# A change to a kernel

A Trainium2 kernel in raw Bass. Each change is traced through the code before it is run; then its result is given, and at the end why.

## The inputs

From the reference program:

~~~python
kernel_name = 'mk_cond_resid_d4_seqx_r8_0c6b38'
~~~

The reference program's inputs, by name, type and shape:

~~~text
x: float32 [32, 32, 256]
itok_B_0_7: int32 [32]
fside_8xS_0: float32 [8, 32]
itok_B_1_198: int32 [32]
itok_Bx257_0_4111: int32 [32, 257]
itok_B_37_3939: int32 [32]
itok_B_0_6: int32 [32]
L0_cond_weights: float32 [8, 32, 32]
L1_cond_weights: float32 [200, 32, 32]
L2_cond_Wq: float32 [256, 256]
L2_cond_Wk: float32 [128, 256]
L2_cond_Wv: float32 [128, 256]
L2_cond_Wo: float32 [256, 256]
L2_cond_q_norm_scale: float32 [32]
L2_cond_k_norm_scale: float32 [32]
L2_cond_k_blocks: float32 [4112, 4, 16, 32]
L2_cond_v_blocks: float32 [4112, 4, 16, 32]
L3_cond_W: float32 [256, 256]
L3_cond_A: float32 [8, 16, 256]
L3_cond_Bm: float32 [8, 256, 16]
L3_cond_scalings: float32 [8]
~~~

## The kernel

This version passes the check below. Parts that the changes do not touch are left out, as marked.

~~~python
import concourse.bass as bass
from concourse import mybir
from contextlib import ExitStack
import numpy as np
B, T, D = 32, 32, 256
TOK = B * T
NT = TOK // 128
BT = 128 // T
S0, S1 = 8, 200
H, G, HD = 8, 4, 32
BLK, WIN, NBLK = 16, 128, 257
NPOOL = 16 * NBLK
# ... lines 13 to 21 stand in the diff
EPS = 1e-6
BIG = float(2.0 ** 100)
MAGIC = 1.5 * 2.0 ** 23
TWO_PI_HI = 6.28125
TWO_PI_LO = float(2 * np.pi - 6.28125)
# ... lines 27 to 33 stand in the diff
    for name, n in table:
# ... lines 35 to 39 left out
def constants():
    p = np.arange(128)
# ... lines 42 to 50 stand in the diff
    v["half"] = (p % 2)[:, None]
# ... lines 52 to 57 left out
    v["inv_freq"] = np.repeat(inv[None].astype(np.float32), 128, 0)
# ... lines 59 to 65 stand in the diff
    c = np.arange(NKEY)
# ... lines 67 to 70 left out
def build(nc, x, index_rows, fside, table, w0, w1, wqkvT_in, woT_in, norm_scales, kblocks, vblocks, w3T_in,
          aT_in, bT_in, scaling_rows, const_a, const_b, out):
    f32, bf16, i32 = mybir.dt.float32, mybir.dt.bfloat16, mybir.dt.int32
    ALU, ACT, AX = mybir.AluOpType, mybir.ActivationFunctionType, mybir.AxisListType
# ... lines 75 to 81 stand in the diff
    with ctx:
        def sb(name, shape, dt=f32):
            return ctx.enter_context(nc.sbuf_tensor(name, shape, dt))
        def sem(name):
            return ctx.enter_context(nc.semaphore(name))
        ca = sb("ca", [128, WA])
        cb = sb("cb", [128, WB])
        def A_(name):
            return ca[:, AT_A[name][0]:AT_A[name][1]]
        def B_(name):
            return cb[:, AT_B[name][0]:AT_B[name][1]]
        ident = B_("ident")
# ... lines 94 to 101 stand in the diff
        rblk = sb("rblk", [128, RT])
# ... lines 103 to 109 left out
        wlive = sb("wlive", [128, 8])
        dead = sb("dead", [128, 8])
        hot = sb("hot", [S0, B])
        bias_all = sb("bias_all", [128, NT, BT])
        bias = sb("bias", [128, NT])
# ... lines 115 to 119 left out
        rope_c = sb("rope_c", [128, 2 * NT, HD])
# ... lines 121 to 127 stand in the diff
        w0_sb = sb("w0_sb", [128, 2, 32])
# ... lines 129 to 136 stand in the diff
        abT = sb("abT", [128, 512])
        sq_a = sb("sq_a", [128, NT // 2, 384])
        ra = sb("ra", [128, 2, 12, HD])
# ... lines 140 to 154 stand in the diff
        xT = kt[:, 0:2048].rearrange("p (c t) -> p c t", c=2)
# ... lines 156 to 163 left out
        rrow = vflat[:, 3456:3456 + NR]
        rtmp = eq[:, 0:RT * B].rearrange("p (j b) -> p j b", j=RT)
        pick4 = eq[:, 512:640].rearrange("p (v n b) -> p v n b", v=4, b=BT)
        pick0 = vflat[:, 3584:5632].rearrange("p (k n) -> p k n", k=2)
# ... lines 168 to 178 stand in the diff
        P = P_.rearrange("p (k g c) -> p k g c", k=3, g=2)
        PT_, at = carve(at, 2 * 512)
# ... lines 181 to 190 stand in the diff
        oT = sb("oT", [128, 2, 128])
# ... lines 192 to 194 left out
        bank = [ctx.enter_context(nc.psum_tensor(f"bank{i}", [128, 512], f32)) for i in range(8)]
        s_vec = sem("s_vec")
# ... lines 197 to 202 left out
        s_w3 = sem("s_w3")
        s_g1 = sem("s_g1")
        s_rt = sem("s_rt")
        s_wt = sem("s_wt")
# ... lines 207 to 213 stand in the diff
        v_column = sem("v_column")
# ... lines 215 to 219 left out
        v_oh = sem("v_oh")
        v_keep = sem("v_keep")
        v_x1 = sem("v_x1")
# ... lines 223 to 232 stand in the diff
        v_max = sem("v_max")
# ... lines 234 to 236 left out
        v_xam = sem("v_xam")
# ... lines 238 to 251 stand in the diff
        a_trig = sem("a_trig")
        a_wrow = sem("a_wrow")
# ... lines 254 to 256 left out
        a_z = sem("a_z")
        a_dist = sem("a_dist")
        a_qt = sem("a_qt")
        a_t1 = sem("a_t1")
# ... lines 261 to 265 left out
        p_l1 = sem("p_l1")
# ... lines 267 to 270 left out
        p_t1 = sem("p_t1")
# ... lines 272 to 279 left out
        PICK_BANK = [0, 1]
        L0_BANK = [3, 4]
        L1_BANK = [5, 6]
        XT_BANK = [7, 2]
        Z_BANK = [4, 5, 6]
        QT_BANK = [0, 1]
        T1_BANK = [2, 3, 7, 4, 5, 6]
        S_BANK = [0, 1, 2]
        PT_BANK = [3, 4]
# ... lines 289 to 291 left out
        def adapter_bank(n):
# ... lines 293 to 313 stand in the diff
            sp.dma_start(vec_i[:, :, :], index_rows.partition_broadcast(128)).then_inc(s_vec, 16)
            sp.dma_start(ca[:, :], const_a).then_inc(s_ca, 16)
            sp.dma_start(w0_sb[:, :, :], w0.rearrange("(k s) c d -> (s c) k d", k=2)).then_inc(s_w0, 16)
            sp.dma_start(fside_sb[:, :, :], fside.rearrange("s (a d) -> s a d", a=1).broadcast_to([S0, BT, HD]))\
# ... lines 318 to 323 stand in the diff
            sp.dma_start(scal[:, :], scaling_rows).then_inc(s_small, 16)
# ... lines 325 to 331 stand in the diff
                sp.dma_start(out_rows[:, n, :], xs[:, n, :]).then_inc(s_out, 16)
            sp.wait_ge(s_out, 16 * NT)
        @block.gpsimd
        def _(pool):
# ... lines 336 to 369 stand in the diff
            for n in range(NT):
                pool.wait_ge(a_qt, n + 1)
                if n >= NQB:
                    pool.wait_ge(p_s, BT * (n - NQB + 1))
                for g in range(G):
                    src = QT[:, BT * n:BT * n + BT, :]
                    pool.tensor_tensor(QB[:, n % NQB, :, g // 2, 64 * (g % 2):64 * (g % 2) + 64], src,
                                       A_("batch_in_tile")[:, g:g + 1].unsqueeze(2).broadcast_to([128, BT, 2 * T]),
                                       ALU.mult).then_inc(g_qb, 1)
                if n < NT - 1:
                    for b in range(BT * (n + 1), BT * (n + 2)):
# ... lines 381 to 386 stand in the diff
            for n in range(NT):
# ... lines 388 to 392 left out
                    .then_inc(a_perm, 4)
# ... lines 394 to 400 stand in the diff
                                     bank[XT_BANK[n % 2]][:, 0:256].rearrange("p (c t) -> p c t", c=2),
                                     ACT.Copy).then_inc(a_xt, 1)
# ... lines 403 to 415 stand in the diff
                act.wait_ge(p_qt, n + 1)
                src = bank[QT_BANK[n % 2]][:, 0:256].rearrange("p (h b t) -> p b h t", h=2, b=BT)
                dst = QT[:, BT * n:BT * n + BT, :].rearrange("p b (h t) -> p b h t", h=2)
                nc.scalar.activation(dst, src, ACT.Copy).then_inc(a_qt, 1)
            def root(m):
# ... lines 421 to 435 stand in the diff
                    root(n // 2 - 2)
                act.wait_ge(p_z, n + 1)
                z = bank[Z_BANK[n % 3]]
                nc.scalar.activation(squares(n, 1), z[:, 0:384].unsqueeze(1), ACT.Square).then_inc(a_sq, 1)
# ... lines 440 to 451 stand in the diff
                    act.wait_ge(g_mask, b - 1)
                nc.scalar.activation(dist[:, b % 2, :], B_("distance"), ACT.Square, bias=mid[:, 3, b:b + 1])\
                    .then_inc(a_dist, 1)
# ... lines 455 to 468 stand in the diff
                act.wait_ge(p_t1, k + 1)
                nc.scalar.activation(t1_dst(k), t1_src(k), ACT.Copy).then_inc(a_t1, 1)
                if k >= BLK and k % 2 == 0:
                    distances((k - BLK) // 2)
            def pt_out(b):
# ... lines 474 to 476 left out
                nc.scalar.activation(PT[0:HK, b % 2, :], bank[PT_BANK[b % 2]][0:HK, :], ACT.Copy).then_inc(a_pt, 1)
# ... lines 478 to 504 left out
        def _(dve):
            V = nc.vector
            chain = [0]
            def link(ins):
                chain[0] += 1
                ins.then_inc(v_chain, 1)
                dve.wait_ge(v_chain, chain[0])
            def blocks_of(dst, src):
                link(V.tensor_scalar(dst, src, (1.0 - BLK) / 2, 1.0 / BLK, ALU.add, ALU.mult))
                link(V.tensor_scalar(dst, dst, MAGIC, None, ALU.add))
                link(V.tensor_scalar(dst, dst, MAGIC, None, ALU.subtract))
# ... lines 516 to 544 stand in the diff
            link(V.scalar_tensor_tensor(wkv[:, 1:2], wkv[:, 2:3], float(-BLK), wkv[:, 0:1], ALU.mult, ALU.add))
            link(V.tensor_tensor(wkv[:, 3:4], wkv[:, 2:3], A_("half"), ALU.add))
# ... lines 547 to 552 stand in the diff
                                src.unsqueeze(2).broadcast_to([128, 4, BT, 32]),
                                A_("batch_in_tile").unsqueeze(1).unsqueeze(3).broadcast_to([128, 4, BT, 32]),
                                ALU.mult).then_inc(v_bd, 1)
# ... lines 556 to 559 left out
            link(V.tensor_scalar(tok[:, 0, :], tokv[:, 2, :], A_("channel"), None, ALU.add))
            blocks_of(tok[:, 2, :], tok[:, 0, :])
# ... lines 562 to 567 stand in the diff
            link(V.tensor_reduce(bias[:, :], bias_all[:, :, :], AX.X, ALU.add))
# ... lines 569 to 573 left out
            def add_mix0(g):
                dve.wait_ge(p_l0, g + 1)
                for n in (2 * g, 2 * g + 1):
                    V.scalar_tensor_tensor(xs[:, n, :], bank[L0_BANK[g % 2]][:, 256 * (n % 2):256 * (n % 2) + 256],
                                           bias[:, n:n + 1], xs[:, n, :], ALU.add, ALU.add).then_inc(v_x1, 1)
            def add_mix1(g):
                dve.wait_ge(p_l1, g + 1)
                V.tensor_tensor(xs[:, 2 * g:2 * g + 2, :],
# ... lines 582 to 593 stand in the diff
            V.tensor_copy(rblk[0:RP[0], 0:2], rblk_i[0:RP[0], 0:2])
# ... lines 595 to 600 stand in the diff
                                 A_("inv_freq").unsqueeze(1).broadcast_to([128, 2 * NT, 16]), ALU.mult))
            for k in range(2):
                turned = V.tensor_scalar(turn[:, k, :, :], ang[:, :, :], float(1 / (2 * np.pi)), 0.25 * k,
# ... lines 604 to 607 left out
            dve.wait_ge(a_wrow, 3)
            eq3 = eq.rearrange("p (j q) -> p j q", j=8)
            for j in range(8):
                struck = V.scalar_tensor_tensor(eq3[:, j, :], wrow[:, 128 * j:128 * j + 128], wblk[:, j:j + 1],
                                                B_("later"), ALU.is_equal, ALU.mult, accum_out=dead[:, j:j + 1])
# ... lines 613 to 626 stand in the diff
            link(reduced)
            link(V.scalar_tensor_tensor(red[:, :, :, :], turn[:, :, :, :], -TWO_PI_LO, red[:, :, :, :],
                                        ALU.mult, ALU.add))
# ... lines 630 to 645 stand in the diff
                scaled = V.tensor_scalar(nscale[:, k, :], nscale[:, k, :], 1.0, factor * float(HD) ** 0.5,
# ... lines 647 to 650 left out
            for k in range(2):
                t = slice(NT * k, NT * k + NT)
                for f, (dst, sc) in enumerate(((rope_s, nsign), (rope_c, nscale))):
                    last = V.tensor_tensor(
# ... lines 655 to 659 left out
            def sum_squares(m):
# ... lines 661 to 676 stand in the diff
                if m >= 1:
                    dve.wait_ge(v_rope, 2 * m)
# ... lines 679 to 684 left out
                                              table[:, u, :].unsqueeze(2).broadcast_to([128, 2, G, HD]), ALU.mult)
# ... lines 686 to 696 stand in the diff
                                rb[:, :, :, :].rearrange(half_turn, k=2)[:, :, ::-1, :], ALU.add)
# ... lines 698 to 704 left out
                rotated.then_inc(v_rope, 1)
# ... lines 706 to 720 stand in the diff
# ... lines 721 to 725 left out
            def add_attention(n):
                dve.wait_ge(p_y, n + 1)
                V.tensor_tensor(xs[:, n, :], tail_bank(n)[:, 0:256], xs[:, n, :], ALU.add).then_inc(v_x3, 1)
# ... lines 729 to 734 left out
            def add_last(n):
                dve.wait_ge(p_h, n + 1)
                V.tensor_tensor(xs[:, n, :], tail_bank(n)[:, 0:256], xs[:, n, :], ALU.add).then_inc(v_fin, 1)
            for i in range(B + 7):
                if i < B:
                    dve.wait_ge(p_s, i + 1)
                    dve.wait_ge(g_mask, i + 1)
                    if i >= 3:
# ... lines 743 to 749 stand in the diff
                if i < B and i % 2 == 0:
# ... lines 751 to 753 left out
                    V.tensor_copy(V2[0:HK, i % 4:i % 4 + 2, :],
                                  bank[V2_BANK][0:HK, :].rearrange("p (b n) -> p b n", b=2)).then_inc(v_v2, 1)
# ... lines 756 to 764 left out
        def _(pe):
# ... lines 766 to 770 left out
            for h in range(2):
# ... lines 772 to 777 left out
                last.then_inc(p_pick, 1)
            pe.wait_ge(v_hot, 1)
            M(bank[2][:, 0:B], fside_sb[:, :, :].rearrange("s a d -> s (a d)"), hot[:, :], start=True, stop=True)\
                .then_inc(p_bias, 1)
            def spread_block_numbers():
                pe.wait_ge(s_cb, 16)
                pe.wait_ge(v_blk, 2)
# ... lines 785 to 791 stand in the diff
                for g in range(4):
# ... lines 793 to 797 left out
                    else:
# ... lines 799 to 811 stand in the diff
# ... lines 812 to 816 left out
                for c in range(2):
                    last = M(bank[XT_BANK[n % 2]][:, 256 + 128 * c:384 + 128 * c], half(xs, c, n),
                             perm[:, n, :], start=True, stop=True, is_transpose=True)
                last.then_inc(p_xt, 1)
            def queries(n):
                pe.wait_ge(v_rope, 2 * (n // 2) + 1)
                if n >= 2:
                    pe.wait_ge(a_qt, n - 1)
                for h in range(2):
                    last = X(bank[QT_BANK[n % 2]][:, 128 * h:128 * h + 128],
                             qr[:, n, 128 * h:128 * h + 128], ident)
                last.then_inc(p_qt, 1)
# ... lines 829 to 848 stand in the diff
# ... lines 849 to 851 left out
                for c in range(2):
# ... lines 853 to 882 stand in the diff
                n = b // BT
                if b % BT == 0:
                    pe.wait_ge(g_qb, G * (n + 1))
                z = bank[S_BANK[b % 3]][:, 0:2 * NKEY].rearrange("p (g c) -> p g c", g=2)
                for g in range(2):
                    last = M(z[:, g, :], QB[:, n % NQB, b % BT, g, :], KT[:, b, :], start=True, stop=True)
                last.then_inc(p_s, 1)
# ... lines 890 to 906 left out
            def weigh(b):
# ... lines 908 to 911 left out
                for c in range(2):
                    for g in range(G):
                        last = M(bank[O_BANK][32 * g:32 * g + 32, 64 * (b % BT):64 * (b % BT) + 64],
# ... lines 915 to 917 left out
# ... lines 918 to 923 stand in the diff
                for h in range(2):
                    last = M(tail_bank(n)[:, 0:256], oT[:, h, :], woT[:, h, :], start=(h == 0), stop=(h == 1))
                last.then_inc(p_y, 1)
            def turn_x3(n):
                pe.wait_ge(v_x3, n + 1)
                for c in range(2):
                    last = X(tail_bank(n)[:, 128 * c:128 * c + 128], half(xs, c, n), ident)
                last.then_inc(p_x3t, 1)
# ... lines 932 to 937 left out
            def adapter_out(n):
# ... lines 939 to 943 left out
                M(tail_bank(n)[:, 0:256], xam[:, :], abT[:, 256:512], start=False, stop=True).then_inc(p_h, 1)
            pe.wait_ge(v_mask, 1)
# ... lines 946 to 952 stand in the diff
# ... lines 953 to 972 left out
        args.append(nc.dram_tensor(name, a.shape, _mybir.dt.from_np(a.dtype), kind="ExternalInput").ap())
# ... lines 974 to 997 left out
~~~

## The check

Each version is built for the chip and then run in the instruction-level simulator with its race detector on. The run must end, and the outputs must be finite and agree with the reference within bounds. A version can fail by a data race, a semaphore race, a deadlock, NaN or inf, wrong values, a read of memory that it has not written, or a refusal by the build. The simulator fills memory that was never written with NaN and refuses most reads of bytes that still belong to an earlier tile. The race detector takes semaphore waits and drains, with what follows from them, as order. Queue order serves between TensorE's matmuls and transposes, except in the row-tile case below; on another engine it does not order a compute instruction's write after an earlier compute instruction's read, whatever the distance. It also counts as data races, when nothing orders them, two engines on one PSUM bank and 32-partition quadrant, reads included; two matmuls from different row tiles of one tiling mode into one bank and quadrant; and two Pool instructions in which different Q7 cores both read or both write the same 16 partitions, the cores being counted from each operand's start partition. A wait on an engine's compute instruction covers its earlier compute instructions. Most reads of SBUF or PSUM bytes last written under another tensor's name are refused, padding included.

## Change 1, to the kernel above

~~~diff
--- before.py
+++ after.py
@@ -13,9 +13,9 @@
 NSLOT = (WIN - 1 + T + BLK - 2) // BLK + 1
 NKEY = NSLOT * BLK
 HK = NKEY // 2
-BR = 128 // NSLOT
-RT = (B + BR - 1) // BR
-RP = [min(BR, B - j * BR) * NSLOT for j in range(RT)]
+RT = 3
+RP = [112, 112, 128]
+RO = [0, 112, 224]
 NR = B * NSLOT
 NA, RANK = 8, 16
 SCALE = 256.0 ** -0.5
@@ -27,7 +27,7 @@
 PI_SAFE = 3.1415925
 COLS_A = [("batch_in_tile", BT), ("channel", 1), ("read_batch", RT * B), ("slot", RT), ("read_row", RT),
           ("write_batch", B), ("half", 1), ("write_row", 1), ("offset", 8), ("code", 1), ("adapter", 1),
-          ("index", 1), ("inv_freq", 16), ("half_sign", 32), ("subject", 2), ("same_channel", 32), ("other_parity", 2)]
+          ("index", 1), ("inv_freq", 16), ("half_sign", 32), ("subject", 2), ("same_channel", 32)]
 COLS_B = [("ident", 128), ("iota", 128), ("later", 128), ("distance", NKEY)]
 def columns(table):
     at, out = 0, {}
@@ -42,9 +42,10 @@
     v = {}
     v["batch_in_tile"] = (p[:, None] // T == np.arange(BT)[None]).astype(np.float32)
     v["channel"] = (p % 32)[:, None]
-    rb = np.arange(RT)[None] * BR + p[:, None] // NSLOT
+    row = np.array(RO)[None] + p[:, None]
+    rb = row // NSLOT
     v["read_batch"] = (rb[:, :, None] == np.arange(B)[None, None]).reshape(128, -1)
-    v["slot"] = np.repeat((p % NSLOT)[:, None], RT, 1)
+    v["slot"] = row % NSLOT
     v["read_row"] = rb * NBLK
     wb = (p % 64) // 2
     v["write_batch"] = wb[:, None] == np.arange(B)[None]
@@ -59,7 +60,6 @@
     v["half_sign"] = np.repeat(np.where(np.arange(32) < 16, 1.0, -1.0)[None], 128, 0)
     v["subject"] = p[:, None] // 32 + 4 * np.arange(2)[None]
     v["same_channel"] = (p[:, None] % 32) == np.arange(32)[None]
-    v["other_parity"] = np.where((p // 64)[:, None] == np.arange(2)[None], 0.0, -100000.0)
     v["ident"] = p[:, None] == p[None]
     v["iota"] = np.repeat(p[None], 128, 0)
     v["later"] = (p[None] > p[:, None]) & (p[None] // 64 == p[:, None] // 64)
@@ -75,7 +75,6 @@
     x_rows = x.rearrange("(n b) t d -> (b t) n d", b=BT)
     out_rows = out.rearrange("(n b) t d -> (b t) n d", b=BT)
     table_rows = table.rearrange("b (n o) -> (b n) o", o=1)
-    w1_rows = w1.rearrange("s c d -> (s c) d")
     k_rows = kblocks.rearrange("n g o d -> n (g o d)")
     v_rows = vblocks.rearrange("n g o d -> n (g o d)")
     ctx = ExitStack()
@@ -94,8 +93,6 @@
         vec_i = sb("vec_i", [128, 4, B], i32)
         vec = sb("vec", [128, 4, B])
         tokv = sb("tokv", [128, 4, NT])
-        idx1f = sb("idx1f", [128, NT])
-        idx1 = sb("idx1", [128, NT], i32)
         rkv = sb("rkv", [128, 4, RT])
         ridx = sb("ridx", [128, RT], i32)
         rblk_i = sb("rblk_i", [128, RT], i32)
@@ -121,7 +118,7 @@
         rope_s = sb("rope_s", [128, 2 * NT, HD])
         dist = sb("dist", [128, 2, NKEY])
         mid = sb("mid", [128, 4, B])
-        kept = dist[0:BLK, :, :].rearrange("p k c -> p (k c)")
+        kept = dist[:, :, :].rearrange("p k c -> p (k c)")
         fside_sb = sb("fside_sb", [S0, BT, HD])
         scal = sb("scal", [128, 1])
         amask = sb("amask", [128, B])
@@ -129,8 +126,8 @@
         subj = sb("subj", [128, 2, B])
         wg = sb("wg", [128, NT, 32])
         xs = sb("xs", [128, NT, D])
-        kz = sb("kz", [128, RT, BLK * 128])
-        early = kz[:, :, :].rearrange("p j n -> p (j n)")
+        diag = sb("diag", [128, RT, BLK, 32])
+        early = sb("early", [128, 2048])
         bd = early[:, 0:2048].rearrange("p (m n q) -> p m n q", m=2, n=NT)
         wqkvT = sb("wqkvT", [128, 2, 512])
         w3T = sb("w3T", [128, 2, D])
@@ -140,15 +137,14 @@
         rb = sb("rb", [128, 2, 12, HD])
         ss = sb("ss", [128, 3, NT, 12])
         eps = sb("eps", [128, 1])
-        strip = sb("strip", [128, 2 * BLK - 1], bf16)
-        wlive16 = sb("wlive16", [128, BLK])
+        strip = sb("strip", [128, 34])
         qr = sb("qr", [128, NT, D])
         new = sb("new", [128, 8, 2, 128])
         kraw = sb("kraw", [128, RT, BLK * 128])
         vraw = sb("vraw", [128, RT, BLK * 128])
         keep = sb("keep", [128, RT, BLK])
-        parts = sb("parts", [128, 3, NT, 2, 128], bf16)
-        OH = sb("OH", [128, BLK, NR], bf16)
+        OH = sb("OH", [128, NT, NR])
+        masks = sb("masks", [128, 2 * BT, NKEY], bf16)
         KT = sb("KT", [128, B, NKEY])
         VT = sb("VT", [128, B, NKEY])
         kt = KT[:, :, :].rearrange("p b c -> p (b c)")
@@ -168,11 +164,12 @@
         turn = vflat[:, 3840:4352].rearrange("p (k n i) -> p k n i", k=2, n=2 * NT)
         red = vflat[:, 4352:4864].rearrange("p (k n i) -> p k n i", k=2, n=2 * NT)
         ang = vflat[:, 4864:5120].rearrange("p (n i) -> p n i", n=2 * NT)
-        vz, kzc = kz, vraw
         NQB = 3
-        QB = early[:, 0:NQB * 1024].rearrange("p (k b g q) -> p k b g q", k=NQB, b=BT, g=2)
-        masks = early[:, NQB * 1024:NQB * 1024 + B * NKEY // 2].bitcast(bf16).rearrange("p (b c) -> p b c", b=B)
         kflat = kraw[:, :, :].rearrange("p j n -> p (j n)")
+        freed = vraw[:, :, :].rearrange("p j n -> p (j n)")
+        QT = freed[:, 0:2048].rearrange("p (b q) -> p b q", b=B)
+        QB = freed[:, 2048:2048 + NQB * 1024].rearrange("p (k b g q) -> p k b g q", k=NQB, b=BT, g=2)
+        woT = freed[:, 5120:5632].rearrange("p (h o) -> p h o", h=2)
         def carve(at, n):
             return kflat[:, at:at + n], at + n
         P_, at = carve(0, 3 * 2 * NKEY)
@@ -181,10 +178,6 @@
         PT = PT_.rearrange("p (k n) -> p k n", k=2)
         V2_, at = carve(at, 4 * 256)
         V2 = V2_.rearrange("p (k n) -> p k n", k=4)
-        QT_, at = carve(at, B * 2 * T)
-        QT = QT_.rearrange("p (b q) -> p b q", b=B)
-        woT_, at = carve(at, 2 * D)
-        woT = woT_.rearrange("p (h o) -> p h o", h=2)
         x3T_, at = carve(at, 256)
         x3T = x3T_.rearrange("p (c t) -> p c t", c=2)
         xam, at = carve(at, 128)
@@ -207,7 +200,7 @@
         s_k = sem("s_k")
         s_v = sem("s_v")
         s_out = sem("s_out")
-        v_idx1 = sem("v_idx1")
+        v_ridx = sem("v_ridx")
         v_pick0 = sem("v_pick0")
         v_idxt = sem("v_idxt")
         v_hot = sem("v_hot")
@@ -223,10 +216,6 @@
         v_x2 = sem("v_x2")
         v_zread = sem("v_zread")
         v_sums = sem("v_sums")
-        a_first = [sem("a_first_k"), sem("a_first_v")]
-        v_rest = [sem("v_rest_k"), sem("v_rest_v")]
-        a_second = [sem("a_second_k"), sem("a_second_v")]
-        v_third = [sem("v_third_k"), sem("v_third_v")]
         v_mid = sem("v_mid")
         g_mask = sem("g_mask")
         v_rope = sem("v_rope")
@@ -238,14 +227,11 @@
         v_fin = sem("v_fin")
         v_chain = sem("v_chain")
         g_ones = sem("g_ones")
-        v_live = sem("v_live")
-        a_oh = sem("a_oh")
         p_hit = sem("p_hit")
         p_keep = sem("p_keep")
         v_kept = sem("v_kept")
         s_wo = sem("s_wo")
-        g_zk = sem("g_zk")
-        g_zv = sem("g_zv")
+        v_diag = sem("v_diag")
         g_qb = sem("g_qb")
         a_ot = sem("a_ot")
         a_x3t = sem("a_x3t")
@@ -293,21 +279,15 @@
             return bank[TAIL_BANK if n < NT - 1 else S_BANK[0]]
         NT1 = 2 * BLK
         KEEP_AT = 2
-        HITS = {0: range(0, 8), 1: range(8, 16)}
-        def whole(m, kind):
-            return new[:, 2 * m:2 * m + 2, kind, :]
-        def part(i, m, kind):
-            return parts[:, i, 2 * m:2 * m + 2, kind, :]
         def t1_dst(k):
             return (VT if k < BLK else KT)[:, :, NSLOT * (k % BLK):NSLOT * (k % BLK) + NSLOT]
         def t1_src(k):
             return bank[T1_BANK[k % 6]][:, 0:NR].rearrange("p (b s) -> p b s", b=B)
-        OH_DVE = 14
-        def clear_args(dst, raw, j):
-            r = RP[j]
-            return (dst[0:r, j, :].rearrange("p (o g d) -> p g o d", g=G, o=BLK),
-                    raw[0:r, j, :].rearrange("p (g o d) -> p g o d", g=G, o=BLK),
-                    keep[0:r, j, :].unsqueeze(1).unsqueeze(3).broadcast_to([r, G, BLK, HD]))
+        def weights_in(eng, batches):
+            for b in batches:
+                row = eng.value_load(vec_i[0:1, 1, b:b + 1], min_val=0, max_val=S1 - 1)
+                eng.dma_start(wg[32 * (b % BT):32 * (b % BT) + 32, b // BT, :],
+                              w1[bass.ds(row, 1), :, :].rearrange("s c d -> (s c) d")).then_inc(s_g1, 16)
         block = ctx.enter_context(nc.Block())
         @block.sync
         def _(sp):
@@ -318,6 +298,8 @@
                 .then_inc(s_w0, 16)
             sp.dma_start(xs[:, 0:4, :], x_rows[:, 0:4, :]).then_inc(s_x[0], 16)
             sp.dma_start(xs[:, 4:8, :], x_rows[:, 4:8, :]).then_inc(s_x[1], 16)
+            sp.wait_ge(s_vec, 16)
+            weights_in(sp, range(0, B, 2))
             sp.dma_start(cb[:, :], const_b).then_inc(s_cb, 16)
             sp.dma_start(wqkvT[:, :, :], wqkvT_in).then_inc(s_wqkv, 16)
             sp.dma_start(nscale[:, :, :], norm_scales.partition_broadcast(128)).then_inc(s_small, 16)
@@ -325,7 +307,7 @@
             sp.dma_start(w3T[:, :, :], w3T_in).then_inc(s_w3, 16)
             sp.dma_start(abT[:, 0:256].rearrange("p (c n) -> p c n", c=2), aT_in).then_inc(s_w3, 16)
             sp.dma_start(abT[:, 256:512], bT_in).then_inc(s_w3, 16)
-            sp.wait_ge(g_zk, RT)
+            sp.wait_ge(p_t1, BLK)
             sp.dma_start(woT[:, :, :], woT_in).then_inc(s_wo, 16)
             for n in range(NT):
                 sp.wait_ge(v_fin, n + 1)
@@ -336,34 +318,27 @@
             pool.memset(eps[:, :], HD * EPS).then_inc(g_ones, 1)
             pool.memset(strip[:, :], 0.0).then_inc(g_ones, 1)
             pool.wait_ge(g_ones, 2)
-            pool.memset(strip[:, BLK - 1:BLK], 1.0).then_inc(g_ones, 1)
+            pool.memset(strip[0:64, 2:3], 1.0).then_inc(g_ones, 1)
+            pool.memset(strip[64:128, 3:4], 1.0).then_inc(g_ones, 1)
             def gather(dst, src, idx, done):
                 pool.indirect_dma_start(out=dst, out_offset=None, in_=src,
                                         in_offset=bass.IndirectOffsetOnAxis(ap=idx, axis=0)).then_inc(done, 16)
-            pool.wait_ge(v_idx1, 1)
-            for n in range(NT):
-                gather(wg[:, n, :], w1_rows, idx1[:, n:n + 1], s_g1)
-            pool.wait_ge(v_idxt, 1)
+            pool.wait_ge(v_ridx, 1)
             for j in range(RT):
                 gather(rblk_i[0:RP[j], j:j + 1], table_rows, ridx[0:RP[j], j:j + 1], s_rt)
+            pool.wait_ge(v_idxt, 1)
             for j in range(2):
                 gather(wtab_i[:, j:j + 1], table_rows, widx[:, j:j + 1], s_wt)
             pool.wait_ge(s_rt, 16 * RT)
             for j in range(RT):
+                gather(vraw[0:RP[j], j, :], v_rows, rblk_i[0:RP[j], j:j + 1], s_v)
+            for j in range(RT):
                 gather(kraw[0:RP[j], j, :], k_rows, rblk_i[0:RP[j], j:j + 1], s_k)
-            for j in range(RT):
-                gather(vraw[0:RP[j], j, :], v_rows, rblk_i[0:RP[j], j:j + 1], s_v)
-            pool.wait_ge(v_keep, 1)
-            for raw, dst, landed, done in ((vraw, vz, s_v, g_zv), (kraw, kzc, s_k, g_zk)):
-                pool.wait_ge(landed, 16 * RT)
-                if dst is kzc:
-                    pool.wait_ge(g_zv, RT)
-                for j in range(RT):
-                    pool.tensor_tensor(*clear_args(dst, raw, j), ALU.mult).then_inc(done, 1)
-            pool.wait_ge(p_t1, BLK)
             def mask(b):
                 pool.wait_ge(a_dist, b + 1)
-                pool.tensor_scalar(masks[:, b, :], dist[:, b % 2, :], (WIN / 2) ** 2, BIG, ALU.is_gt, ALU.mult)\
+                if b >= 2 * BT:
+                    pool.wait_ge(v_max, 2 * (b - 2 * BT) + 2)
+                pool.tensor_scalar(masks[:, b % (2 * BT), :], dist[:, b % 2, :], (WIN / 2) ** 2, BIG, ALU.is_gt, ALU.mult)\
                     .then_inc(g_mask, 1)
             for b in range(BT):
                 mask(b)
@@ -381,6 +356,8 @@
                         mask(b)
         @block.scalar
         def _(act):
+            act.wait_ge(s_vec, 16)
+            weights_in(act, range(1, B, 2))
             act.wait_ge(s_ca, 16)
             act.wait_ge(s_cb, 16)
             act.wait_ge(v_column, 1)
@@ -394,7 +371,7 @@
             act.wait_ge(p_idx, 1)
             for h in range(2):
                 nc.scalar.activation(wrow[:, 512 * h:512 * h + 512], bank[h][:, :], ACT.Copy).then_inc(a_wrow, 1)
-            nc.scalar.activation(rrow, bank[3][:, 0:NR], ACT.Copy).then_inc(a_wrow, 1)
+            nc.scalar.activation(rrow, bank[2][:, 0:NR], ACT.Copy).then_inc(a_wrow, 1)
             for n in range(NT):
                 act.wait_ge(p_xt, n + 1)
                 nc.scalar.activation(xT[:, :, 128 * n:128 * n + 128],
@@ -403,13 +380,6 @@
                 nc.scalar.activation(xTo[:, :, :, BT * n:BT * n + BT, :].rearrange("p c o b i -> p c o (b i)"),
                                      bank[XT_BANK[n % 2]][:, 256:512].rearrange("p (c o e) -> p c o e", c=2, o=BLK),
                                      ACT.Copy).then_inc(a_xt, 1)
-            act.wait_ge(v_live, 1)
-            for o in range(OH_DVE, BLK):
-                nc.scalar.activation(OH[:, o, :], rrow, ACT.Square, bias=wlive16[:, o:o + 1], scale=-1.0)\
-                    .then_inc(a_oh, 1)
-            for o in range(OH_DVE, BLK):
-                act.wait_ge(a_oh, o - OH_DVE + 1)
-                nc.scalar.activation(OH[:, o, :], OH[:, o, :], ACT.Relu, bias=1.0, scale=-1.0).then_inc(a_oh, 1)
             act.wait_ge(v_angles, 1)
             nc.scalar.activation(trig[:, :, :, :], red[:, :, :, :], ACT.Sin).then_inc(a_trig, 1)
             def queries_out(n):
@@ -421,15 +391,6 @@
                 act.wait_ge(v_sums, m + 1)
                 nc.scalar.activation(ss[:, 1, 2 * m:2 * m + 2, :], ss[:, 0, 2 * m:2 * m + 2, :], ACT.Sqrt,
                                      bias=eps[:, 0:1]).then_inc(a_root, 1)
-            def first_part(m, kind):
-                if kind == 0:
-                    act.wait_ge(v_rope, 2 * m + 2)
-                else:
-                    act.wait_ge(a_z, 4 * m + 4)
-                nc.scalar.activation(part(0, m, kind), whole(m, kind), ACT.Copy).then_inc(a_first[kind], 1)
-            def second_part(m, kind):
-                act.wait_ge(v_rest[kind], m + 1)
-                nc.scalar.activation(part(1, m, kind), whole(m, kind), ACT.Copy).then_inc(a_second[kind], 1)
             act.wait_ge(g_ones, 2)
             for n in range(NT):
                 if n >= 4 and n % 2 == 0:
@@ -440,12 +401,7 @@
                 nc.scalar.activation(qr[:, n, :], z[:, 0:256], ACT.Copy).then_inc(a_z, 1)
                 nc.scalar.activation(new[:, n, :, :], z[:, 256:512].rearrange("p (k q) -> p k q", k=2), ACT.Copy)\
                     .then_inc(a_z, 1)
-                if n % 2 == 1:
-                    first_part(n // 2, 1)
-                    if n >= 3:
-                        second_part(n // 2 - 1, 1)
             root(NT // 2 - 2)
-            FIRST_AT, SECOND_AT = (1, 9, 16, 24), (6, 13, 20, 26)
             def distances(b):
                 act.wait_ge(v_mid, 1)
                 if b >= 2:
@@ -455,14 +411,7 @@
             for k in range(NT1):
                 if k == 8:
                     root(NT // 2 - 1)
-                if k == 5:
-                    second_part(NT // 2 - 1, 1)
-                if k in FIRST_AT:
-                    first_part(FIRST_AT.index(k), 0)
-                if k in SECOND_AT:
-                    second_part(SECOND_AT.index(k), 0)
                 if k == BLK:
-                    act.wait_ge(g_zk, RT)
                     act.wait_ge(v_sums, NT // 2)
                 if k >= BLK and k % 2 == 0:
                     queries_out((k - BLK) // 2)
@@ -516,29 +465,23 @@
             dve.wait_ge(s_vec, 16)
             dve.wait_ge(s_ca, 16)
             link(V.tensor_copy(vec[:, :, :], vec_i[:, :, :]))
-            link(V.tensor_tensor(pick4[:, :, :, :], vec[:, :, :].rearrange("p v (n b) -> p v n b", b=BT),
-                                 A_("batch_in_tile").unsqueeze(1).unsqueeze(1).broadcast_to([128, 4, NT, BT]),
-                                 ALU.mult))
-            link(V.tensor_reduce(tokv[:, :, :], pick4[:, :, :, :], AX.X, ALU.add))
-            link(V.tensor_scalar(idx1f[:, :], tokv[:, 1, :], 32.0, A_("channel"), ALU.mult, ALU.add))
-            V.tensor_copy(idx1[:, :], idx1f[:, :]).then_inc(v_idx1, 1)
-            for k in range(2):
-                picked = V.tensor_scalar(subj[:, k, :], vec[:, 0, :], A_("subject")[:, k:k + 1], None, ALU.is_equal)
-            link(picked)
-            for h in range(2):
-                b = slice(B // 2 * h, B // 2 * h + B // 2)
-                V.tensor_tensor(pick0[:, :, 512 * h:512 * h + 512].rearrange("p k (b c) -> p k b c", c=32),
-                                subj[:, :, b].unsqueeze(3).broadcast_to([128, 2, B // 2, 32]),
-                                A_("same_channel").unsqueeze(1).unsqueeze(1).broadcast_to([128, 2, B // 2, 32]),
-                                ALU.mult).then_inc(v_pick0, 1)
-            V.tensor_scalar(hot[:, :], vec[0:S0, 0, :], A_("index")[0:S0, :], None, ALU.is_equal).then_inc(v_hot, 1)
             link(V.tensor_tensor(rtmp[:, :, :], A_("read_batch").rearrange("p (j b) -> p j b", j=RT),
                                  vec[:, 2, :].unsqueeze(1).broadcast_to([128, RT, B]), ALU.mult))
             link(V.tensor_reduce(rkv[:, 0, :], rtmp[:, :, :], AX.X, ALU.add))
             link(V.tensor_scalar(rkv[:, 1, :], rkv[:, 0, :], float(1 - WIN), 0.0, ALU.add, ALU.max))
             blocks_of(rkv[:, 2, :], rkv[:, 1, :])
             link(V.tensor_tensor(rkv[:, 0, :], rkv[:, 2, :], A_("slot"), ALU.add))
-            V.tensor_tensor(ridx[:, :], rkv[:, 0, :], A_("read_row"), ALU.add)
+            V.tensor_tensor(ridx[:, :], rkv[:, 0, :], A_("read_row"), ALU.add).then_inc(v_ridx, 1)
+            for k in range(2):
+                picked = V.tensor_scalar(subj[:, k, :], vec[:, 0, :], A_("subject")[:, k:k + 1], None, ALU.is_equal)
+            link(picked)
+            def pick(h):
+                b = slice(B // 2 * h, B // 2 * h + B // 2)
+                V.tensor_tensor(pick0[:, :, 512 * h:512 * h + 512].rearrange("p k (b c) -> p k b c", c=32),
+                                subj[:, :, b].unsqueeze(3).broadcast_to([128, 2, B // 2, 32]),
+                                A_("same_channel").unsqueeze(1).unsqueeze(1).broadcast_to([128, 2, B // 2, 32]),
+                                ALU.mult).then_inc(v_pick0, 1)
+            pick(0)
             link(V.tensor_tensor(wtmp[:, :], A_("write_batch"), vec[:, 2, :], ALU.mult))
             link(V.tensor_reduce(wkv[:, 0:1], wtmp[:, :], AX.X, ALU.add))
             blocks_of(wkv[:, 2:3], wkv[:, 0:1])
@@ -547,6 +490,12 @@
             link(V.tensor_tensor(wkv[:, 4:5], wkv[:, 3:4], A_("write_row"), ALU.add))
             V.tensor_copy(widx[:, 0:1], wkv[:, 4:5])
             V.tensor_scalar(widx[:, 1:2], wkv[:, 4:5], 1.0, None, ALU.add).then_inc(v_idxt, 1)
+            pick(1)
+            V.tensor_scalar(hot[:, :], vec[0:S0, 0, :], A_("index")[0:S0, :], None, ALU.is_equal).then_inc(v_hot, 1)
+            link(V.tensor_tensor(pick4[:, :, :, :], vec[:, :, :].rearrange("p v (n b) -> p v n b", b=BT),
+                                 A_("batch_in_tile").unsqueeze(1).unsqueeze(1).broadcast_to([128, 4, NT, BT]),
+                                 ALU.mult))
+            link(V.tensor_reduce(tokv[:, :, :], pick4[:, :, :, :], AX.X, ALU.add))
             def block_diagonal(m, h, src):
                 n = slice(4 * h, 4 * h + 4)
                 V.tensor_tensor(bd[:, m, n, :].rearrange("p n (b d) -> p n b d", b=BT),
@@ -562,6 +511,9 @@
             link(V.scalar_tensor_tensor(tok[:, 1, :], tok[:, 2, :], float(-BLK), tok[:, 0, :], ALU.mult, ALU.add))
             V.tensor_scalar(tok[:, 2, :], tok[:, 1, :], 8.0, A_("code"), ALU.mult, ALU.add).then_inc(v_column, 1)
             picked_weights(1)
+            dve.wait_ge(s_g1, 16 * B)
+            block_diagonal(1, 0, wg[:, 0:4, :])
+            block_diagonal(1, 1, wg[:, 4:8, :])
             dve.wait_ge(p_bias, 1)
             link(V.tensor_tensor(bias_all[:, :, :], bank[2][:, 0:B].rearrange("p (n b) -> p n b", b=BT),
                                  A_("batch_in_tile").unsqueeze(1).broadcast_to([128, NT, BT]), ALU.mult))
@@ -582,12 +534,7 @@
                                 bank[L1_BANK[g % 2]][:, :].rearrange("p (n d) -> p n d", n=2),
                                 xs[:, 2 * g:2 * g + 2, :], ALU.add).then_inc(v_x2, 1)
             add_mix0(0)
-            dve.wait_ge(s_g1, 16 * NT)
-            block_diagonal(1, 0, wg[:, 0:4, :])
             add_mix0(1)
-            block_diagonal(1, 1, wg[:, 4:8, :])
-            add_mix0(2)
-            add_mix0(3)
             dve.wait_ge(s_wt, 32)
             dve.wait_ge(s_rt, 16 * RT)
             link(V.tensor_copy(wtab[:, 0:2], wtab_i[:, :]))
@@ -595,6 +542,8 @@
             link(V.tensor_tensor(wtab[:, 2:3], wtab[:, 1:2], wtab[:, 0:1], ALU.subtract))
             V.tensor_copy(rblk[0:RP[2], 2:3], rblk_i[0:RP[2], 2:3]).then_inc(v_blk, 1)
             V.tensor_scalar(wblk[:, :], wrap[:, :], wtab[:, 2:3], wtab[:, 0:1], ALU.mult, ALU.add).then_inc(v_blk, 1)
+            add_mix0(2)
+            add_mix0(3)
             add_mix1(0)
             add_mix1(1)
             link(V.tensor_tensor(ang[:, :, :], pos[:, :].unsqueeze(2).broadcast_to([128, 2 * NT, 16]),
@@ -613,14 +562,10 @@
             link(struck)
             add_mix1(2)
             link(V.scalar_tensor_tensor(wlive[:, :], dead[:, :], -10000.0, wblk[:, :], ALU.mult, ALU.add))
-            V.tensor_tensor(wlive16[:, :].rearrange("p (j k) -> p j k", k=2),
-                            wlive[:, :].unsqueeze(2).broadcast_to([128, 8, 2]),
-                            A_("other_parity").unsqueeze(1).broadcast_to([128, 8, 2]), ALU.add).then_inc(v_live, 1)
-            dve.wait_ge(v_live, 1)
-            for o in range(OH_DVE):
+            for o in range(NT):
                 if o == 2:
                     add_mix1(3)
-                V.tensor_scalar(OH[:, o, :], rrow, wlive16[:, o:o + 1], None, ALU.is_equal).then_inc(v_oh, 1)
+                V.tensor_scalar(OH[:, o, :], rrow, wlive[:, o:o + 1], None, ALU.is_equal).then_inc(v_oh, 1)
             for k in range(2):
                 reduced = V.scalar_tensor_tensor(red[:, k, :, :], turn[:, k, :, :], -TWO_PI_HI, ang[:, :, :],
                                                  ALU.mult, ALU.add)
@@ -630,16 +575,23 @@
             link(V.tensor_scalar(red[:, 1, :, :], red[:, 1, :, :], float(np.pi / 2), None, ALU.add))
             V.tensor_scalar(red[:, :, :, :], red[:, :, :, :], PI_SAFE, -PI_SAFE, ALU.min, ALU.max)\
                 .then_inc(v_angles, 1)
-            dve.wait_ge(p_hit, BLK)
-            V.tensor_scalar(kept, bank[0][0:BLK, 0:NR], -1.0, 1.0, ALU.mult, ALU.add).then_inc(v_kept, 1)
+            dve.wait_ge(p_hit, 1)
+            V.tensor_scalar(kept, bank[0][:, 0:NR], -1.0, 1.0, ALU.mult, ALU.add).then_inc(v_kept, 1)
             link(V.tensor_scalar(mid[:, 0, :], vec[:, 2, :], float(1 - WIN), 0.0, ALU.add, ALU.max))
             blocks_of(mid[:, 1, :], mid[:, 0, :])
             link(V.scalar_tensor_tensor(mid[:, 2, :], mid[:, 1, :], float(BLK), vec[:, 2, :], ALU.mult, ALU.subtract))
             V.tensor_scalar(mid[:, 3, :], mid[:, 2, :], WIN / 2 - 0.5, None, ALU.add).then_inc(v_mid, 1)
             dve.wait_ge(p_keep, 1)
-            V.tensor_copy(keep[0:RP[0], 0:2, :], bank[1][0:RP[0], 0:2 * BLK].rearrange("p (j o) -> p j o", j=2))
-            V.tensor_copy(keep[0:RP[2], 2, :], bank[1][0:RP[2], 2 * BLK:3 * BLK]).then_inc(v_keep, 1)
-            dve.wait_ge(v_keep, 1)
+            for j in range(RT):
+                kept_rows = V.tensor_copy(
+                    keep[0:RP[j], j, :].rearrange("p (k q r) -> p q k r", k=2, q=4),
+                    bank[1][0:RP[j], 128 * j:128 * j + 128].rearrange("p (q k r) -> p q k r", q=4, k=16)[:, :, 0:2, :])
+            link(kept_rows)
+            for rows, js in ((RP[0], slice(0, 2)), (RP[2], slice(2, 3))):
+                count = js.stop - js.start
+                V.tensor_tensor(diag[0:rows, js, :, :], keep[0:rows, js, :].unsqueeze(3).broadcast_to([rows, count, BLK, 32]),
+                                A_("same_channel")[0:rows, :].unsqueeze(1).unsqueeze(1)
+                                .broadcast_to([rows, count, BLK, 32]), ALU.mult).then_inc(v_diag, 1)
             dve.wait_ge(s_small, 32)
             dve.wait_ge(a_trig, 1)
             for k, factor in enumerate((-SCALE, 1.0)):
@@ -661,16 +613,7 @@
                 dve.wait_ge(a_sq, 2 * m + 2)
                 V.tensor_reduce(ss[:, 0, 2 * m:2 * m + 2, :], squares(2 * m, 2).rearrange("p n (h d) -> p n h d", h=12),
                                 AX.X, ALU.add).then_inc(v_sums, 1)
-            def rest(m, kind):
-                dve.wait_ge(a_first[kind], m + 1)
-                V.tensor_tensor(whole(m, kind), whole(m, kind), part(0, m, kind), ALU.subtract)\
-                    .then_inc(v_rest[kind], 1)
-            def third_part(m, kind):
-                dve.wait_ge(a_second[kind], m + 1)
-                V.tensor_tensor(part(2, m, kind), whole(m, kind), part(1, m, kind), ALU.subtract)\
-                    .then_inc(v_third[kind], 1)
             sum_squares(0)
-            rest(0, 1)
             for m in range(NT // 2):
                 t, u = slice(2 * m, 2 * m + 2), slice(NT + 2 * m, NT + 2 * m + 2)
                 dve.wait_ge(a_z, 4 * m + 4)
@@ -686,11 +629,6 @@
                 rotated.then_inc(v_zread, 1)
                 if m < NT // 2 - 1:
                     sum_squares(m + 1)
-                if m < 2:
-                    rest((1, 3)[m], 1)
-                    third_part((0, 2)[m], 1)
-                if m >= 1:
-                    rest(m - 1, 0)
                 dve.wait_ge(v_zread, m + 1)
                 half_turn = "p n h (k i) -> p (n h) k i"
                 V.tensor_tensor(ra[:, :, :, :].rearrange(half_turn, k=2), ra[:, :, :, :].rearrange(half_turn, k=2),
@@ -706,15 +644,6 @@
                 V.tensor_tensor(new[:, t, 0, :].rearrange("p n (h d) -> p n h d", h=G), ra[:, :, H:12, :],
                                 ss[:, 2, t, H:12].unsqueeze(3).broadcast_to([128, 2, G, HD]), ALU.mult)\
                     .then_inc(v_rope, 1)
-                if m == 0:
-                    rest(2, 1)
-                    third_part(1, 1)
-                if m == 1:
-                    third_part(3, 1)
-                if m >= 1:
-                    third_part(m - 1, 0)
-            rest(NT // 2 - 1, 0)
-            third_part(NT // 2 - 1, 0)
             V.tensor_scalar(amask[:, :], vec[:, 3, :], A_("adapter"), scal[:, 0:1], ALU.is_equal, ALU.mult)\
                 .then_inc(v_mask, 1)
             def normalise(b):
@@ -743,7 +672,7 @@
                         dve.wait_ge(p_pt, i - 2)
                     for g in range(2):
                         V.tensor_tensor_reduce(P[:, i % 3, g, :], bank[S_BANK[i % 3]][:, NKEY * g:NKEY * g + NKEY],
-                                               masks[:, i, :], 1.0, BIG, ALU.add, ALU.min,
+                                               masks[:, i % (2 * BT), :], 1.0, BIG, ALU.add, ALU.min,
                                                nmax[:, i, g:g + 1]).then_inc(v_max, 1)
                 if 1 <= i < B + 1:
                     normalise(i - 1)
@@ -785,7 +714,7 @@
                 for j in range(8):
                     X(bank[j // 4][:, 128 * (j % 4):128 * (j % 4) + 128], wblk[:, j:j + 1].broadcast_to([128, 128]), ident)
                 for j in range(RT):
-                    last = X(bank[3][:, BR * NSLOT * j:BR * NSLOT * j + RP[j]],
+                    last = X(bank[2][:, RO[j]:RO[j] + RP[j]],
                              rblk[0:RP[j], j:j + 1].broadcast_to([RP[j], 128]), ident[0:RP[j], 0:RP[j]])
                 last.then_inc(p_idx, 1)
             for m, (banks, done, added) in enumerate(((L0_BANK, p_l0, v_x1), (L1_BANK, p_l1, v_x2))):
@@ -799,13 +728,14 @@
                         pe.wait_ge(v_x1, 2 * (g + 1))
                         if g >= 2:
                             pe.wait_ge(v_x2, g - 1)
-                        if g == 2:
+                        if g == 0:
                             spread_block_numbers()
                     for n in (2 * g, 2 * g + 1):
                         last = M(bank[banks[g % 2]][:, 256 * (n % 2):256 * (n % 2) + 256], bd[:, m, n, :],
                                  xs[:, n, :], start=True, stop=True)
                     last.then_inc(done, 1)
             pe.wait_ge(a_perm, 2 * NT)
+            pe.wait_ge(a_wrow, 3)
             for n in range(NT):
                 pe.wait_ge(v_x2, n // 2 + 1)
                 if n >= 2:
@@ -829,20 +759,18 @@
             pe.wait_ge(s_wqkv, 16)
             pe.wait_ge(a_xt, 2 * NT)
             for n in range(NT):
-                if n in HITS:
-                    pe.wait_ge(g_ones, 3)
-                    for o in HITS[n]:
-                        if o < OH_DVE:
-                            pe.wait_ge(v_oh, o + 1)
-                        else:
-                            pe.wait_ge(a_oh, BLK - OH_DVE + o - OH_DVE + 1)
-                        M(bank[0][0:BLK, 0:NR], strip[:, BLK - 1 - o:2 * BLK - 1 - o], OH[:, o, :],
-                          start=(o == 0), stop=(o == BLK - 1), skip_group_check=True).then_inc(p_hit, 1)
+                if n == 1:
+                    pe.wait_ge(g_ones, 4)
+                    for j in range(NT):
+                        pe.wait_ge(v_oh, j + 1)
+                        q = slice(32 * (j % 4), 32 * (j % 4) + 32)
+                        last = M(bank[0][q, 0:NR], strip[:, 2 - 2 * (j // 4):34 - 2 * (j // 4)], OH[:, j, :],
+                                 start=(j < 4), stop=(j >= 4), tile_position=(0, 32 * (j % 4)), skip_group_check=True)
+                    last.then_inc(p_hit, 1)
                 if n == KEEP_AT:
                     pe.wait_ge(v_kept, 1)
                     for j in range(RT):
-                        last = X(bank[1][0:RP[j], BLK * j:BLK * j + BLK],
-                                 kept[:, BR * NSLOT * j:BR * NSLOT * j + RP[j]], ident[0:BLK, 0:BLK])
+                        last = X(bank[1][0:RP[j], 128 * j:128 * j + 128], kept[:, RO[j]:RO[j] + RP[j]], ident)
                     last.then_inc(p_keep, 1)
                 if n >= 3:
                     pe.wait_ge(a_z, 2 * (n - 2))
@@ -853,30 +781,36 @@
                     last = M(z[:, 256:512], xTo[:, c, 2 * n:2 * n + 2, :, :].rearrange("p o b i -> p (o b i)"),
                              wqkvT[:, c, 256:512], start=(c == 0), stop=(c == 1))
                 last.then_inc(p_z, 1)
-            for k in range(NT1):
+            for k in range(0, NT1, 4):
                 kind, o = k // BLK, k % BLK
-                clean = (vz, kzc)[kind]
-                z = bank[T1_BANK[k % 6]]
-                if k == 3:
+                raw = (vraw, kraw)[kind]
+                z = [bank[T1_BANK[(k + i) % 6]] for i in range(4)]
+                if k == 0:
+                    pe.wait_ge(v_diag, 2)
+                    pe.wait_ge(s_v, 16 * RT)
                     pe.wait_ge(a_z, 2 * NT)
-                if kind == 1 and o % 2 == 0:
+                if k == BLK:
+                    pe.wait_ge(s_k, 16 * RT)
+                if kind == 1:
                     queries(o // 2)
-                if k == 0:
-                    pe.wait_ge(g_zv, RT)
-                if k == BLK:
-                    pe.wait_ge(g_zk, RT)
-                if k >= 6:
-                    pe.wait_ge(a_t1, k - 5)
+                    queries(o // 2 + 1)
+                if k >= 4:
+                    pe.wait_ge(a_t1, k - 2)
                 for j in range(RT):
-                    M(z[:, BR * NSLOT * j:BR * NSLOT * j + RP[j]],
-                      clean[0:RP[j], j, 128 * o:128 * o + 128], ident[0:RP[j], 0:RP[j]],
-                      start=(j == 0), stop=False, is_transpose=True, skip_group_check=True)
-                if o % 4 == 0:
-                    pe.wait_ge(v_third[1 - kind], o // 4 + 1)
-                for i in range(3):
-                    last = M(z[:, 0:NR], parts[:, i, o // 2, 1 - kind, :], OH[:, o, :], start=False, stop=(i == 2),
-                             skip_group_check=True)
-                last.then_inc(p_t1, 1)
+                    for shift in range(4):
+                        for i in range(4):
+                            r = (i + shift) % 4
+                            w = min(32, RP[j] - 32 * r)
+                            rows = slice(32 * r, 32 * r + w)
+                            M(z[i][:, RO[j] + 32 * r:RO[j] + 32 * r + w], raw[rows, j, 128 * (o + i):128 * (o + i) + 128],
+                              diag[rows, j, o + i, 0:w], start=(j == 0 and shift == 0), stop=False,
+                              tile_position=(32 * r, 0), skip_group_check=True)
+                if kind == 1:
+                    pe.wait_ge(v_rope, 2 * (o // 4) + 2)
+                for i in range(4):
+                    writers = slice(64 * (i % 2), 64 * (i % 2) + 64)
+                    M(z[i][:, 0:NR], new[writers, (o + i) // 2, 1 - kind, :], OH[writers, (o + i) // 2, :], start=False,
+                      stop=True, tile_position=(64 * (i % 2), 0), skip_group_check=True).then_inc(p_t1, 1)
             def scores(b):
                 if b >= 3:
                     pe.wait_ge(v_max, 2 * (b - 2))
@@ -918,6 +852,7 @@
                                  start=(c == 0), stop=(c == 1))
                 last.then_inc(p_o, 1)
             def project(n):
+                pe.wait_ge(s_wo, 16)
                 pe.wait_ge(a_ot, n + 1)
                 if 1 <= n < NT - 1:
                     pe.wait_ge(v_fin, n)
@@ -946,7 +881,6 @@
             pe.wait_ge(a_t1, NT1)
             pe.wait_ge(a_qt, NT)
             pe.wait_ge(s_w3, 48)
-            pe.wait_ge(s_wo, 16)
             for i in range(B + 7):
                 n, r = (i - 7) // BT, (i - 7) % BT
                 if i < B:
~~~

### Trace

1. Hunks in order.
 - Constants: RT=3, RP=[112,112,128], RO=[0,112,224]; `read_batch`, `slot`, `read_row` come from `row`; `other_parity` goes.
 - Buffers: `idx1`, `kz`, `parts`, `wlive16` go; `diag`, a separate `early`, fp32 `OH` [128,8,352] and `masks` with 8 slots come; QT, QB and woT move into `vraw`.
 - Semaphores: `v_idx1`, `a_first`, `v_rest`, `a_second`, `v_third`, `v_live`, `a_oh`, `g_zk`, `g_zv` go; `v_ridx` and `v_diag` come.
 - SP and ACT: `weights_in` with `value_load`; woT waits on `p_t1`; rrow is read from bank 2.
 - Pool: strip in two halves, gathers reordered, clearing removed, mask slots reused.
 - DVE: read indices first, `block_diagonal(1,...)` earlier, `keep` permuted, `diag` built, splitting removed.
 - PE: block numbers at g == 0, hits in column tiles, `kept` transposed in full, and the key/value gather as 32-row-tile matmuls.

2. Row split. NSLOT = (127+32+14)//16+1 = 11, NKEY = 176, NR = 352. 112+112+128 = 352. Row 0 gives batch 0, slot 0; row 112 (j=1, p=0) gives batch 10, slot 2; row 351 gives batch 31, slot 10. `RO[j]:RO[j]+RP[j]` tiles 0..352 exactly.

3. Space. `kz` 24576, `parts` 12288 and OH 11264 bytes leave. `diag` 6144, `early` 8192, OH 11264 and `masks` 2816 enter. The total shrinks. bd needs 2·8·128 = 2048 floats, the size of `early`. In `freed`, QT ends at 2048, QB at 5120 and woT at 5632, within 6144.

4. `weights_in`: SP issues 16 and ACT 16 DMAs, each adding 16 to `s_g1`, so 512; DVE waits `16 * B` = 512, a full total that no partial mix can meet. b=0 lands in partitions 0..31 of tile 0, b=17 in 32..63 of tile 4, b=31 in 96..127 of tile 7. Both engines wait `s_vec` before loading the index. Closed by `dve.wait_ge(s_g1, 16 * B)`.

5. Does `spread_block_numbers` at g == 0 deadlock? It needs `v_blk` 2. DVE raises that after `add_mix0(0)` and `add_mix0(1)`, which need `p_l0` 2. PE has issued all four m=0 groups, and the bank-reuse guards there need only the first two additions. `add_mix0(2)` follows with `p_l0` 3 available. Bank 2 held the bias product, read by DVE before `add_mix0(0)`, and `v_x1` ≥ 2 covers that read. Its next writer is XT_BANK[1], which now stands behind `pe.wait_ge(a_wrow, 3)`. No cycle and no bank conflict.

6. Hits. For j<4 the strip slice starts at column 2, so local columns 0 and 1 carry the two 64-row parities; for j≥4 it starts at 0, so local columns 2 and 3. The output row is 32q+2k+r with j=4k+q. All 32 columns of every quadrant are written, so the `kept` read finds no unwritten rows. `start=(j < 4)` clears once per quadrant. These are column tiles in disjoint quadrants with one row tile, which queue order covers. `keep`'s "(k q r)" gives o = 8k+2q+r, the position 2j+r. Correct.

7. Mask slots. b=8 waits `v_max` ≥ 2, both groups of b=0. Pool reaches masks 8..11 after QB 1, whose `a_qt` comes from the ACT loop; that loop issues distances only up to b=7, needing `g_mask` 6, which masks 0..7 supply. DVE meanwhile can work on b=0..3. No cycle shows here.

8. T1 bank reuse. At k=4 the banks are T1[4],[5],[0],[1]; the wait is `a_t1` ≥ 2, which frees T1[0] and T1[1]. At k=28 it is 26, enough for copies 22..25. The first trip uses banks 2,3,7,4, and `a_z` 16 frees bank 4. Sufficient.

9. Order between the gather matmuls. The writing lines are
 `for shift in range(4): for i in range(4): r = (i + shift) % 4`, with `tile_position=(32 * r, 0)` into `z[i]`.
 First trip, k=0, j=0. Shift 0: row tile 0 writes bank 2, tile 1 bank 3, tile 2 bank 7, tile 3 bank 4. Shift 1: row tile 1 writes bank 2, tile 2 bank 3, tile 3 bank 7, tile 0 bank 4.
 Question: what orders tile 0's write into bank 2 with tile 1's write into bank 2? There is no semaphore wait between them. Row tile 1's own preceding matmul went to bank 3, which says nothing about row tile 0. Both outputs take all 128 partitions, hence all four quadrants, at columns 0..31 and 32..63 of one 2 KiB bank. The Trainium skill's PSUM page states that different row tiles may not access the same bank at the same time, that software must synchronise them, and that distinct columns do not help. The check's detector lets queue order serve on TensorE except across row tiles of one tiling mode in one bank and quadrant. The rotation only keeps the four matmuls of one shift on different banks; it spaces the repeats on a bank four issues apart, and distance is not order.
 Middle trip k=12 and last trip k=28 repeat it on other banks: k=28 starts at T1_BANK[4], bank 5. The pattern stands on every trip, so this is a data race.

10. The closing writers use `tile_position=(64 * (i % 2), 0)`. Each bank receives one such matmul per trip, a different tiling mode from the 32-row ones, so they do not pair with each other. The count of `p_t1` is 4 per trip, 32 in all; woT's wait on 16 follows the last V read of `vraw`.

11. Values. The gathered row is `"n g o d -> n (g o d)"`, and the removed `clear_args` turned (g o d) into (o g d). The new stationary operand is `raw[rows, j, 128 * (o + i):128 * (o + i) + 128]`, straight from the gathered row. Chunk 1 of a (g o d) row holds group 0, tokens 4..7, not the four groups of token 1. The output partitions must be group·32+channel, to match `new[..., 0, :]`. No printed line regroups the row, so keys and values of the old blocks would be mixed: finite but wrong outputs.

12. Other legality. The diag product has four dimensions, legal in SBUF. `w = min(32, RP[j] - 32 * r)` is 16 for r=3 with 112 rows, starting at partition 96, a legal quadrant. `v_diag` reaches 2 from two products, and PE waits for both. The old `v_keep` waiters on Pool and DVE are gone.

13. Weighing. Two faults are found. The row-tile writes into one bank are met during the run, on the first V trip, under every schedule, with no wait to order them. The lost regrouping would show only when the outputs are compared. The forecast is that the race detector stops this version on PSUM bank 2 at k=0, with wrong values behind it.

Verdict before the run: it fails with a data race (chance of passing: 4 in 100).

### Result

The version failed with a data race.

~~~text
PsumBankConflict: PSUM bank conflict (core 0): PE WRITE(bank2) and the earlier PE WRITE(bank2) both use PSUM bank 2, partitions 0-31, and nothing orders them: the earlier instruction is PE instruction #120 and engine PE is only synchronized with PE instructions through #119. PSUM collision: two Tensor Engine matmuls from different row tiles (stationary operands at SBUF partitions 0 and 32, tiling mode 32x128) write the same PSUM bank quadrant (partitions 0-127 and 0-127) without ordering. The PE array runs different row tiles of one tiling mode concurrently; on trn2 this is NRT error 1004 (PSUM_COLLISION) at 4 or more fp32 columns per matmul and silently wrong sums at 1-2 columns.
Prior Instruction I-2039 :  PE Matmult wait:S[a_z]>=16 out=[dt.float32@bank2_set:[[512, 128], [1, 32]]] in=[dt.float32@diag_set:[[1536, 32], [1, 32]], dt.float32@vraw_set:[[6144, 32], [1, 128]]] start_tensor_calc=True stop_tensor_calc=False tile_size=(32, 128) tile_position=(0, 0) 
Current Instruction I-2043 :  PE Matmult out=[dt.float32@bank2_set+32:[[512, 128], [1, 32]]] in=[dt.float32@diag_set+49152:[[1536, 32], [1, 32]], dt.float32@vraw_set+196608:[[6144, 32], [1, 128]]] start_tensor_calc=False stop_tensor_calc=False tile_size=(32, 128) tile_position=(32, 0) 
~~~

## Trying a fix

Step 9 found this: prior I-2039 (PE #120, row tile 0) and current I-2043 (row tile 32) meet on bank 2, with PE synchronized only through #119. Each `shift` must wait for the previous one. Step 11's lost regrouping needs mending at the same matmul.

~~~diff
--- before.py
+++ after.py
@@ -229,4 +229,5 @@
         g_ones = sem("g_ones")
         p_hit = sem("p_hit")
+        p_shift = sem("p_shift")
         p_keep = sem("p_keep")
         v_kept = sem("v_kept")
@@ -799,11 +800,16 @@
                 for j in range(RT):
                     for shift in range(4):
+                        pe.wait_ge(p_shift, 3 * k + 4 * j + shift)
                         for i in range(4):
                             r = (i + shift) % 4
                             w = min(32, RP[j] - 32 * r)
                             rows = slice(32 * r, 32 * r + w)
-                            M(z[i][:, RO[j] + 32 * r:RO[j] + 32 * r + w], raw[rows, j, 128 * (o + i):128 * (o + i) + 128],
-                              diag[rows, j, o + i, 0:w], start=(j == 0 and shift == 0), stop=False,
-                              tile_position=(32 * r, 0), skip_group_check=True)
+                            for g in range(G):
+                                at = BLK * HD * g + HD * (o + i)
+                                last = M(z[i][32 * g:32 * g + 32, RO[j] + 32 * r:RO[j] + 32 * r + w],
+                                         raw[rows, j, at:at + HD], diag[rows, j, o + i, 0:w],
+                                         start=(j == 0 and shift == 0), stop=False,
+                                         tile_position=(32 * r, 32 * g), skip_group_check=True)
+                        last.then_inc(p_shift, 1)
                 if kind == 1:
                     pe.wait_ge(v_rope, 2 * (o // 4) + 2)
~~~

Each shift's last matmul raises `p_shift`; twelve shifts per trip of four give the count `3 * k + 4 * j + shift`, so different row tiles are ordered on every bank. Four group slices fill the four output quadrants as group·32+channel, each cleared once by its own `start`. New risks are the 32-by-32 tiles, and a later fault in mask-slot reuse or aliases that the stopped run never reached. A pass is likely. Chance of passing: 78 in 100.

The patched version passed the check.

The pass confirms that the waits order the row tiles and that the outputs agree; neither hunk ran alone, and nothing ran on a chip. The patch cures the fault. "Each `shift` must wait for the previous one" is too strong: order is needed only per bank and quadrant, and `a_t1` already covers the first shift of each later trip. Given up are overlap between shifts and single full-width outputs: four matmuls replace each.

## Why change 1 failed

The deciding rule is in the check and the Trainium skill's PSUM page: different row tiles of one tiling mode may not write one bank and quadrant unordered, and queue order does not cover them. Before the change, each gather matmul started at partition 0, in one row tile.

For the values, the output partitions must follow `new`: group, then channel.

A chip can meet this fault if the two overlap: the PSUM page measured error 1004 at 4 or more fp32 columns, and these matmuls write 32 or 16 columns.

The trace in hindsight. Step 9 decided it. One claim there is false: "Middle trip k=12 and last trip k=28 repeat it on other banks". 12 % 6 is 0, so k=12 uses banks 2, 3, 7, 4 again; of these two trips only k=28 starts elsewhere, at bank 5.

Step 5 rested on left-out lines for the m=0 bank guards.

Step 11 named a second fault, which no run showed, because the race stopped the first one. The code supports it: 128 elements of a (g o d) row are four tokens of one group, while `new` is laid out by group and channel. The patched version lacks this fault: it takes 32 columns per group at `BLK * HD * g + HD * (o + i)`.

To carry over. When a change lets different row tiles of one tiling mode write one PSUM bank and quadrant, list the row tile of each write there in turn and look for a semaphore wait or drain that orders each change of row tile; interleaving over banks is not order.
